# A change to a kernel

A Trainium2 kernel in raw Bass. Each change is traced through the code before it is run; then its result is given, and at the end why.

## The inputs

From the reference program:

~~~python
kernel_name = 'mk_gnn_resnorm_d1_gnn_r8_fbd0d4'
_drawn_inputs = setup_inputs
def setup_inputs(seed: int=0):
    np.random.seed(seed)
    _w = jnp.asarray
    def _rec_inputs():
        import jax
        import jax.numpy as jnp
        _gk = jax.random.key(seed)
        x = -0.0002117 + 1 * jax.random.normal(jax.random.fold_in(_gk, 1), (1250, 1024), jnp.float32)
        src = jax.random.randint(jax.random.fold_in(_gk, 2), (40000,), 0, 1250, jnp.int32)
        dst = jnp.minimum((1250 * jax.random.uniform(jax.random.fold_in(_gk, 3), (40000,)) ** 2.0).astype(jnp.int32), 9999)
        _o = jnp.argsort(dst, stable=True)
        src = src[_o]
        dst = dst[_o]
        return (x, src, dst)
    x, src, dst = _rec_inputs()
    def _L0_gnn_setup():
        import jax, jax.numpy as jnp
        import numpy as np
        N_NODES = 3125
        N_EDGES = 50000
        D = 1024
        def _sage_layer(h, edge_src, edge_dst, deg_inv, W_self, W_neigh, b):
            msg = h[edge_src]
            agg = jax.ops.segment_sum(msg, edge_dst, num_segments=h.shape[0])
            mean = agg * deg_inv[:, None]
            return h @ W_self + mean @ W_neigh + b
        key = jax.random.key(seed)
        ks = jax.random.split(key, 8)
        s = 1.0 / np.sqrt(D)
        return {'x': jax.random.normal(ks[0], (N_NODES, D), dtype=jnp.float32), 'edge_src': jax.random.randint(ks[1], (N_EDGES,), 0, N_NODES, dtype=jnp.int32), 'edge_dst': jax.random.randint(ks[2], (N_EDGES,), 0, N_NODES, dtype=jnp.int32), 'W_self0': jax.random.normal(ks[3], (D, D), dtype=jnp.float32) * s, 'W_neigh0': jax.random.normal(ks[4], (D, D), dtype=jnp.float32) * s, 'b0': jnp.zeros((D,), dtype=jnp.float32), 'W_self1': jax.random.normal(ks[5], (D, D), dtype=jnp.float32) * s, 'W_neigh1': jax.random.normal(ks[6], (D, D), dtype=jnp.float32) * s, 'b1': jnp.zeros((D,), dtype=jnp.float32)}
    _L0_gnn_all = _L0_gnn_setup()
    _L0_gnn_in = {k: v for k, v in _L0_gnn_all.items() if k in ('W_self0', 'W_neigh0', 'b0', 'W_self1', 'W_neigh1', 'b1')}
    del _L0_gnn_all
    return {'x': x, 'src': src, 'dst': dst, 'L0_gnn_W_self0': _L0_gnn_in['W_self0'], 'L0_gnn_W_neigh0': _L0_gnn_in['W_neigh0'], 'L0_gnn_b0': _L0_gnn_in['b0'], 'L0_gnn_W_self1': _L0_gnn_in['W_self1'], 'L0_gnn_W_neigh1': _L0_gnn_in['W_neigh1'], 'L0_gnn_b1': _L0_gnn_in['b1']}
def setup_inputs(seed=0):
    import zlib
    import numpy as np
    out = dict(_drawn_inputs(seed))
    spreads = {'L0_gnn_b0': (0.0, 0.1), 'L0_gnn_b1': (0.0, 0.1)}
    factors = {}
    for name, (base, spread) in spreads.items():
        noise = np.random.default_rng([zlib.crc32(name.encode()), seed]).standard_normal(out[name].shape)
        drawn = base * np.exp(spread * noise) if base else spread * noise
        out[name] = jnp.asarray(drawn.astype(out[name].dtype))
    for name, factor in factors.items():
        out[name] = (out[name] * factor).astype(out[name].dtype)
    return out
~~~

## The kernel

This version passes the check below. Parts that the changes do not touch are left out, as marked.

~~~python
from contextlib import ExitStack
import concourse.bass as bass
from concourse import mybir
ALU = mybir.AluOpType
ACT = mybir.ActivationFunctionType
AX = mybir.AxisListType
F32 = mybir.dt.float32
F16 = mybir.dt.float16
BF16 = mybir.dt.bfloat16
I32 = mybir.dt.int32
U16 = mybir.dt.uint16
RMAX = bass.bass_isa.ReduceOp.max
P = 128
WIN = 14
CK = 2
GR = 2
RING = 4
HOT = 8
LOT = 8
def gnn_kernel(nc, x, src, dst, Wn0, Ws0, b0, Wn1, Ws1, b1, out):
    N, D = x.shape
    E = src.shape[0]
    TP = 128
    EP = 125
    JT = -(-N // TP)
    NP = JT * TP
    LAST = N - (JT - 1) * TP
    KT = D // P
    HD = D // 2
    GE = CK * EP
    GC = GR * CK
    NG = E // GE
    NWIN = CK * -(-N // (CK * WIN))
    NPAD = NP
    HN = JT * WIN
    NB = NG * CK
    assert JT == 10 and 4 * NP <= 5120
    assert TP == P and NWIN % CK == 0 and NWIN * WIN <= NPAD and D == P * KT and E == GE * NG and HD <= 512 and CK * HN <= 512
    CH = [420, 420, N - 840]
    CO = [0, 420, 840]
    CD = [420, 420, NP - 840]
    DEG = (6, 7, 2)
    SELF = (4, 5, 3)
    BLK = JT * P
    RE = GR * GE
    NR = NG // GR
    HR = NR // CK
    HW = NWIN // CK
    SPREAD = (GC + 2) * NR + GR + GC + GC - 1
    GT = 8
    AHEAD = 2
    IT = JT // 2
    KEPT = KT - 1
    FIRST = GT * (JT - AHEAD)
    MORE = 3 * GT
    NEXT = NG - GT - (KEPT - 1) // 2 * MORE - FIRST
# ... lines 57 to 63 stand in the diff
    ORDER7 = [(0, 1), (0, 2), (1, 1), (1, 2)]
    for pair in range(IT):
        ORDER7 += [(pair, m) for m in ((5, 6, 3, 7, 2) if pair == IT - 1 else (5, 6, 3, 7) if pair == 0 else
                                       (6, 3, 7) if pair == 1 else (2, 5, 6, 3, 7))]
        ORDER7 += [(pair + 1, 1 if pair else 5)] if pair < IT - 1 else []
        ORDER7 += [(pair, 4)]
    AT7 = {pm: e for e, pm in enumerate(ORDER7)}
    NP7 = len(ORDER7)
    SUMS = {5: 0, 6: 1, 3: 2, 7: 3}
    SUM7 = [(phase, p, m) for phase in range(2) for p, m in ORDER7 if m in SUMS]
    KEEP7 = [pm for pm in ORDER7 if pm[1] in (1, 5, 6)]
    MADE7 = [pm for pm in ORDER7 if pm[1] in (2, 3, 7, 4)]
    MADE3 = [pm for pm in ORDER7 if pm[1] in (2, 3, 7)]
    ROW7 = {}
    for pair in range(IT):
        ROW7[AT7[pair, 3 if pair < IT - 1 else 2]] = 2 * pair
        ROW7[AT7[pair, 4]] = 2 * pair + 1
    TORDER = (1, 2, 3, 7, 5, 6, 4)
    STEP7 = ((0, 1), (2, 3), (4, 5, 6), ())
    START7 = 4
    def behind(e):
        return {0: (4,), 1: (5,), 2: (6, 7), 3: (8, 9), 4: (10, 11)}.get(e, (e + ITEMS,) if e + ITEMS < NP7 else ())
    TILES_B = [t for p in range(1, IT) for t in (p, p + IT)] + [0, IT]
    assert GT == KT == HOT == LOT and NR * RE == E and NP7 == ITEMS * IT and len(TORDER) == ITEMS
    def groups_of(t):
        if isinstance(t, int) and t < AHEAD:
            return 0, 0
        return GT * t - AHEAD * GT, GT
    def at(s0, g, n):
        return (s0 + g if isinstance(s0, int) else g) % n
    assert groups_of(JT - 1)[0] + groups_of(JT - 1)[1] == FIRST
    with ExitStack() as ctx:
        def sb(name, shape, dt):
            return ctx.enter_context(nc.sbuf_tensor(name, shape, dt))
        def sem(name):
            return ctx.enter_context(nc.semaphore(name))
        xz = sb("xz", [P, 2 * JT * D], F16)
        zh = sb("zh", [P, KT + 1, 2, BLK], F16)
        wn = sb("wn", [P, KT + 1, 2, D], F16)
        ws = sb("ws", [P, KT + 1, 2, D], F16)
        A = sb("A", [P, JT, NPAD], U16)
        scratch = sb("scratch", [P, 5120], F16)
        lohot = sb("lohot", [P, HOT, CK, P], F16)
        table = sb("table", [P, 5, GR * CK, NR], F32)
        basebc = sb("basebc", [P, NB], F32)
        base_i = sb("base_i", [1, NB], I32)
        iota_lo = sb("iota_lo", [P, P], F16)
        iota_q = sb("iota_q", [P, HN], F16)
        ident = sb("ident", [P, P], F32)
        ones = sb("ones", [P, P], F32)
        ones16 = sb("ones16", [P, P], F16)
        dinvT = sb("dinvT", [P, JT], F32)
        b0c = sb("b0c", [P, KT], F32)
        b0h = sb("b0h", [P, KT], F32)
        mx = sb("mx", [P, 5 * KT + 16], F32)
        hsq = sb("hsq", [P, 3 * KT], F32)
        S = sb("S", [P, 64], F32)
        nwin_i = sb("nwin_i", [1, 2], I32)
        SG = sb("SG", [P, 3, GC], F32)
        fl = sb("fl", [P, 8], F32)
        st = sb("st", [P, 4, 4], F32)
        eps = sb("eps", [P, 1], F32)
        ln = sb("ln", [P, 2, 4], F32)
        hstat = sb("hstat", [P, 2, 7], F32)
        ps = ctx.enter_context(nc.psum_tensor("ps", [P, 8, 512], F32))
        xT = [xz[:, i * KT * NP:(i + 1) * KT * NP].rearrange("p (k n) -> p k n", k=KT) for i in range(2)]
        zflat = zh[:].rearrange("p k h n -> p (k h n)")
        xraw = zflat[:, 0:2 * JT * D].bitcast(F32).rearrange("p (j d) -> p j d", j=JT)
        lo, q, hi, dcol, inside = (table[:, i] for i in range(5))
        wrapped = inside.rearrange("p b g -> p (b g)")
        dinvbc = table[:].rearrange("p a k g -> p (a k g)")[:, 0:NP]
        AF = A[:].bitcast(F16)
        A32 = A[:].bitcast(I32)
        QH = HOT * CK * HN
        qhot = scratch[:, 0:QH].rearrange("p (s c n) -> p s c n", s=HOT, c=CK)
        QS = RING * CK * HN
        stage = scratch[:, QH:QH + QS].bitcast(U16).rearrange("p (s c j w) -> p s c j w", s=RING, c=CK, j=JT)
        stage32 = scratch[:, QH:QH + QS].bitcast(I32).rearrange("p (s c j w) -> p s c j w", s=RING, c=CK, j=JT)
        asum = scratch[0:TP, 0:4 * NPAD].rearrange("p (j n) -> p j n", j=4)
        pre = scratch[:, 0:2 * 3 * 420].bitcast(F32).rearrange("p (n c) -> p n c", n=3)
        H = [zflat[:, 2 * k * BLK:2 * (k + 1) * BLK].bitcast(F32) for k in range(KT)]
        Hq = [zflat[:, 2 * HK * q * BLK:2 * HK * (q + 1) * BLK].bitcast(F32).rearrange("p (k n) -> p k n", k=HK)
# ... lines 146 to 148 left out
        WSCUT = 4 * HK * HD
        z1 = [wnflat[:, 0:JT * D].rearrange("p (j d) -> p j d", j=JT),
              wsflat[:, WSCUT:WSCUT + JT * D].rearrange("p (j d) -> p j d", j=JT)]
        Tm = {m: (xz[:, i * WSCUT // 2:(i + 1) * WSCUT // 2] if i < 5 else
                  wsflat[:, (i - 5) * WSCUT // 2:(i - 4) * WSCUT // 2]).rearrange("p (k a d) -> p k a d", k=HK, a=2)
              for i, m in enumerate((1, 2, 4, 5, 6, 7, 3))}
        ring = [wnflat[:, JT * D + i * D:JT * D + (i + 1) * D].rearrange("p (k a n) -> p k a n", k=HK, a=2)
# ... lines 156 to 193 left out
        def bank(b, n=2):
# ... lines 195 to 225 left out
        diag_spread = sem("diag_spread")
# ... lines 227 to 234 left out
        panel_ready = sem("panel_ready")
        high_ready = sem("high_ready")
# ... lines 237 to 239 left out
        A_ready = sem("A_ready")
# ... lines 241 to 249 left out
        hsq_done = sem("hsq_done")
# ... lines 251 to 277 left out
        t_low = sem("t_low")
# ... lines 279 to 298 left out
        def low_part(eng, name, k):
            n = SPLIT.index(name)
# ... lines 301 to 310 left out
        def load_raw(eng, phase, u):
            slot, k = u % 2, u % HK
            if phase == 0 and 2 <= u < HK + 2:
                eng.wait_ge(max_done, 2 * (u - 1))
            elif u >= HK + 2:
                eng.wait_ge(t_low, ITEMS * (HK * phase + u - HK - 1))
            d = (Wn1, Ws1)[phase]
            for q in range(2):
                eng.dma_start(wraw[phase][slot][:, q, :], d[(HK * q + k) * P:(HK * q + k + 1) * P, :]).then_inc(
                    raw_in[slot], 16)
        def raw_landed(eng, phase, u):
            eng.wait_ge(raw_in[u % 2], 32 * ((HK // 2) * phase + u // 2 + 1))
# ... lines 323 to 333 left out
        def operand(p, m):
            lo, up = slice(p * P, (p + 1) * P), slice((p + IT) * P, (p + IT + 1) * P)
            if m in SUMS:
                return sums[SUMS[m]].rearrange("p (k n) -> p k n", k=HK)
            return Hq[0][:, :, lo] if m == 1 else Hq[1][:, :, lo if m == 2 else up]
        def load_slices(eng, turn, start, width):
            for j in range(JT):
                if not (isinstance(turn, int) and turn == 0 and j < 2):
                    eng.wait_ge(rest_used, JT * turn + j - 1)
                eng.dma_start(slices[:, j % 2, 0:width], rest[:, j, bass.ds(start, width)]).then_inc(rest_in[j % 2], 16)
        def slice_in(eng, turn, j):
            eng.wait_ge(rest_in[j % 2], 16 * (turn * (JT // 2) + j // 2 + 1))
# ... lines 346 to 351 left out
        def _(sp):
# ... lines 353 to 369 left out
            nwin = sp.value_load(nwin_i[0:1, 0:1], min_val=1, max_val=NWIN)
            with sp.If(nwin > 1):
# ... lines 372 to 377 left out
            for f in range(KT):
                with sp.If(nwin > 1):
                    for n in range(3):
                        load_slices(sp, UNITS + 3 * f + n, CO[n], CH[n])
                for u in {0: (2, 3), 1: (4, 5), 3: (6,), 5: (7,)}.get(f, ()):
                    load_raw(sp, 0, u)
                for k in {1: (1,), 2: (2, 3), 3: (4,), 4: (5,), 5: (6, 7)}.get(f, ()):
# ... lines 385 to 393 left out
            def tile_slices(n):
                with sp.If(nwin > 1):
                    load_slices(sp, TILES + n, TILES_B[n] * TP, TP)
            sp.wait_ge(product_done, NP7)
            for u in range(HK, HK + 2):
# ... lines 399 to 404 left out
            for n in range(JT - 2):
                sp.wait_ge(y_ready, 2 * n + 2)
                sp.dma_start(partial[TILES_B[n]], xres[n % 2]).then_inc(part_out[n % 2], 16)
                for u in {1: (6,), 3: (7,)}.get(n, ()):
# ... lines 409 to 434 left out
        def _(pool):
# ... lines 436 to 440 left out
            link(pool.memset(ones[:], 1.0))
            link(pool.memset(ones16[:], 1.0))
            link(pool.affine_select(out=ident[:], in_=ones[:], compare_op=ALU.is_equal, fill=0.0, base=0,
# ... lines 444 to 452 left out
            nwin = pool.value_load(nwin_i[0:1, 0:1], min_val=1, max_val=NWIN)
# ... lines 454 to 480 left out
            with pool.If(nwin > 1):
                for turn in range(CK):
                    with pool.Fori(0 if turn else 1, HW) as w:
                        with pool.Fori(0, NG // RING) as i:
                            for r in range(RING):
                                add((w + turn * HW) * NG + RING * i + r, r, False,
                                    [(w + (turn + k) % CK * HW) * (WIN // 2) for k in range(CK)])
# ... lines 488 to 500 left out
        def _(pe):
# ... lines 502 to 511 left out
                    pe.wait_ge(counts_copied, s - banks + 1)
                for k in range(CK):
                    ins = pe.matmul(ps[0:TP, 8 - banks + r, k * HN:(k + 1) * HN], lohot[0:EP, slot, k, :],
                                    qhot[0:EP, slot, k, :], start=True, stop=True)
                ins.then_inc(counts_ready, 1)
            def gram(k):
                pe.wait_ge(w_in[k // 2], 16)
                for m in range(k, k + 2):
                    top = raw(ws, m).rearrange("p k d -> p (k d)").bitcast(BF16).rearrange(
                        "p (f c t) -> p f c t", f=KT, t=2)
                    for f in range(KT):
                        ins = pe.matmul(ps[:, 4, 0:P], top[:, f, :, 1], top[:, f, :, 1],
                                        start=(m == 0 and f == 0), stop=(m == KT - 1 and f == KT - 1))
                if k == KT - 2:
                    ins.then_inc(gram_ready, 1)
            def turn(j):
                pe.wait_ge(x_in[j], 16)
                if j in (1, 2):
                    pe.wait_ge(scale_ready, 1)
                elif j == 3:
                    pe.wait_ge(scale_ready, 3)
                elif j > 3:
                    pe.wait_ge(panel_out, j - 1)
                for k in range(KT):
                    b, o = divmod(k * P, 512)
                    ins = pe.transpose(ps[:, turned(j) + b, o:o + TP], xraw[0:TP, j, k * P:(k + 1) * P],
                                       ident[0:TP, 0:TP])
                ins.then_inc(panel_ready, 1)
            def spread_diag(m):
                pe.wait_ge(diag_ready, m + 1)
                pe.matmul(ps[:, SPREADS[m], 0:P], ones[:], diags[:, m % 2, :], start=True,
                          stop=True).then_inc(diag_spread, 1)
            turn(0)
            spread_diag(0)
            pe.wait_ge(edges_diag, 1)
            pe.matmul(ps[:, 5, 0:SPREAD], ones[0:NR, :], eb, start=True, stop=True).then_inc(edges_spread, 1)
            gram(0)
            turn(1)
            for k in range(2, KT, 2):
                gram(k)
            spread_diag(1)
            turn(2)
            def first_panel(t, k):
                if k == 0:
                    pe.wait_ge(panel_out, t + 1)
                pe.wait_ge(w_high, k + 1)
                for a, b in ((0, 0), (1, 0), (0, 1)):
                    if b and t == 0:
                        pe.wait_ge(w_low, k + 1)
                    for half in range(2):
                        ins = pe.matmul(ps[0:TP, 2 * t + half, :], xT[a][:, k, t * TP:(t + 1) * TP],
                                        wn[:, k, b, half * HD:(half + 1) * HD],
                                        start=(k == 0 and a == 0 and b == 0), stop=(k == KT - 1 and b == 1))
                if k == KT - 1:
                    ins.then_inc(panel_ready, 1)
            def panel(i, r, lhs, w, layer):
                t = 2 * i + r
                pe.wait_ge(panel_out, (1 + layer) * JT + t - 1)
                if layer == 1 and isinstance(t, int) and t == 1:
                    pe.wait_ge(pre_ready, 3 * KT)
                s0, n = groups_of(t)
                for k in range(KT):
                    if layer == 0:
                        late = KT // 2 if isinstance(t, int) and t == AHEAD else 0
                        for g in range(max(k - late, 0) * n // (KT - late), max(k + 1 - late, 0) * n // (KT - late)):
                            count(s0 + g, at(s0, g, RING), at(s0, g, HOT), RING)
                        if isinstance(t, int) and t == 3 and k == KT - 2:
                            pe.wait_ge(panel_out, JT + 3)
                            pe.wait_ge(diag_ready, 4)
                            pe.matmul(ps[:, 0, 0:2 * P], ones[:], wide, start=True, stop=True).then_inc(
                                diag_spread, 1)
                    elif isinstance(i, int) and t == 0:
                        pe.wait_ge(h_low, 3 * (k + 1))
                        pe.wait_ge(w_low, 2 * KT + k + 1)
                    for a, bs in ((0, (0, 1)), (1, (0,))):
                        for b in bs:
                            for half in range(2):
                                ins = pe.matmul(ps[0:TP, 2 * r + half, :], lhs(a, k, t),
                                                w[:, k, b, half * HD:(half + 1) * HD],
                                                start=(k == 0 and a == 0 and b == 0),
# ... lines 592 to 604 stand in the diff
                pe.wait_ge(scale_ready, 4)
                with pe.Fori(2, IT - 1 + layer) as i:
                    for r in range(2):
                        panel(i, r, lhs, w, layer)
                if layer == 0:
                    for r in range(2):
                        panel(IT - 1, r, lhs, w, layer)
            pe.wait_ge(table_ready, 1)
            nwin = pe.value_load(nwin_i[0:1, 0:1], min_val=1, max_val=NWIN)
            node_tiles(lambda a, k, t: xT[a][:, k, bass.ds(t * TP, TP)], wn, 0)
            def self_part(f, n, b, counts, start, many):
                for k in range(KT):
                    for g in range(start + (KT * n + k) * many // (3 * KT), start + (KT * n + k + 1) * many // (3 * KT)):
                        count(counts + g, g % RING, g % HOT, RING)
                    if isinstance(f, int) and f == 1 and n == 0:
                        pe.wait_ge(w_low, KT + k + 1)
                    for a, h in ((0, 0), (0, 1), (1, 0)):
                        ins = pe.matmul(ps[:, b, 0:CH[n]], ws[:, k, a, bass.ds(f * P, P)],
                                        xT[h][:, k, CO[n]:CO[n] + CH[n]],
                                        start=(k == 0 and a == 0 and h == 0), stop=(k == KT - 1 and a == 1))
                ins.then_inc(self_summed, 1)
            for n in range(3):
                if n == 2:
                    pe.wait_ge(panel_out, 2 * JT)
                self_part(1, n, n, FIRST, 0, NEXT)
            with pe.Fori(1, KT // 2) as v:
                for u in range(2):
                    for n in range(3):
                        pe.wait_ge(self_kept, 6 * v + 3 * u + n - 5)
                        self_part(2 * v + u, n, n, v * MORE + (FIRST + NEXT - MORE), u * MORE // 2, MORE // 2)
            self_part(0, 2, SELF[2], NG - 3 * GT, 0, 3 * GT)
            with pe.If(nwin > 1):
                with pe.Fori(1, nwin) as w:
                    with pe.Fori(0, NG // HOT) as i:
                        for r in range(HOT):
                            count(w * NG + HOT * i + r, r % RING, r, RING)
            pe.wait_ge(counts_copied, nwin * NG)
            for n in range(2):
                self_part(0, n, SELF[n], 0, 0, 0)
            def neighbour_part(f, n, with_rest):
                if not isinstance(f, int):
                    pe.wait_ge(pre_ready, 3 * f + n - 2)
                for j in range(JT):
                    z = [zflat[0:TP, bass.ds((2 * f + 2 + a) * BLK + j * P, P)] for a in range(2)]
                    if with_rest:
                        r = slice_in(pe, UNITS + 3 * f + n, j)
                        for a in range(2):
                            ins = pe.matmul(ps[:, n, 0:CH[n]], z[a], r[:, 0:CH[n]], start=(j == 0 and a == 0),
                                            stop=False)
                        ins.then_inc(rest_used, 1)
                    for a in range(2):
                        ins = pe.matmul(ps[:, n, 0:CH[n]], z[a], AF[0:TP, j, CO[n]:CO[n] + CH[n]],
                                        start=(j == 0 and a == 0 and not with_rest), stop=(j == JT - 1 and a == 1))
                ins.then_inc(unit_ready, 1)
            def degrees_with_rest():
                for n in range(3):
                    for j in range(JT):
                        r = slice_in(pe, n, j)
                        pe.matmul(ps[:, DEG[n], 0:CD[n]], ones16[0:TP, :], r[:, 0:CD[n]], start=(j == 0),
                                  stop=False).then_inc(rest_used, 1)
                        ins = pe.matmul(ps[:, DEG[n], 0:CD[n]], ones16[0:TP, :], AF[0:TP, j, CO[n]:CO[n] + CD[n]],
                                        start=False, stop=(j == JT - 1))
                    ins.then_inc(deg_ready, 1)
            def degrees():
                pe.wait_ge(blocks_summed, 3)
                for n in range(3):
                    for j in range(2):
                        ins = pe.matmul(ps[:, DEG[n], 0:CD[n]], ones16[0:TP, :], asum[:, j, CO[n]:CO[n] + CD[n]],
                                        start=(j == 0), stop=(j == 1))
                    ins.then_inc(deg_ready, 1)
            def neighbours(with_rest):
                pe.wait_ge(self_kept, 3 * KEPT)
                if with_rest:
                    degrees_with_rest()
                    neighbour_part(0, 0, with_rest)
                else:
                    neighbour_part(0, 0, with_rest)
                    degrees()
                neighbour_part(0, 1, with_rest)
                pe.wait_ge(deg_read, 3)
                neighbour_part(0, 2, with_rest)
# ... lines 686 to 691 stand in the diff
                pe.wait_ge(item_low, NP7 * phase + e + 1)
                if phase == 0:
                    if p == 0:
                        pe.wait_ge(t_low, ITEMS * (HK - 1) + TORDER.index(m) + 1)
                    if m == 1 and p >= 2:
                        pe.wait_ge(z_low, max(MADE7.index((p - 2, q)) for q in (2, 3, 7, 4)) + 1)
                    if m in (6, 3, 7):
                        pe.wait_ge(kept_ready, KEEP7.index((p, {6: 1, 3: 5, 7: 6}[m])) + 1)
                    if m == 4:
                        pe.wait_ge(c_made, MADE3.index((p, 7)) + 1)
                else:
                    if m == 1 and p >= 2:
                        pe.wait_ge(y_acc, AT7[p - 2, 4] + 1)
                    if m in (6, 3, 7, 4):
                        pe.wait_ge(y_acc, AT7[p, {6: 1, 3: 5, 7: 6, 4: 7}[m]] + 1)
                if phase == 0 and p == 0 and m in (1, 2, 5):
                    pe.wait_ge(pre_ready, 3 * KT - 2 + b)
                if phase == 1 and p == 1 and m == 1:
                    pe.wait_ge(y_ready, 2 * JT)
                slot = ring[(NP7 * phase + e) % SLOTS]
                for k in range(HK):
                    for a, bs in ((0, (0, 1)), (1, (0,))):
                        for w in bs:
                            ins = pe.matmul(ps[:, b, :], slot[:, k, a, :], Tm[m][:, k, w, :],
# ... lines 716 to 721 stand in the diff
                if n >= 2:
                    pe.wait_ge(y_ready, 2 * n - 2)
                elif n == 1 or with_rest:
                    pe.wait_ge(z_low, 4 * IT)
                if n == 0 and not with_rest:
                    pe.wait_ge(z_low, 4 * (IT - 1))
                if with_rest:
                    for j in range(JT):
                        w = slice_in(pe, TILES + n, j)
                        for b in range(2):
                            for half in range(2):
                                ins = pe.matmul(ps[0:TP, g + half, :], w[:, 0:TP],
                                                z1[b][:, j, half * HD:(half + 1) * HD],
                                                start=(j == 0 and b == 0), stop=False)
                        ins.then_inc(rest_used, 1)
                order = [j for p in range(IT) for j in (p, p + IT)]
                for half, js in (((0, order[:-2]), (1, order[:-2]), (0, order[-2:]), (1, order[-2:])) if n == 0 else
                                 ((0, order), (1, order))):
                    if n == 0 and half == 0 and len(js) == 2:
                        pe.wait_ge(z_low, 4 * IT)
                    for j in js:
                        for b in range(2):
                            ins = pe.matmul(ps[0:TP, g + half, :], AF[0:TP, j, t * TP:(t + 1) * TP],
                                            z1[b][:, j, half * HD:(half + 1) * HD],
                                            start=(j == 0 and b == 0 and not with_rest),
                                            stop=(j == JT - 1 and b == 1))
                    if js[-1] == JT - 1:
                        ins.then_inc(out_ready, 1)
# ... lines 750 to 771 stand in the diff
                act.wait_ge(counts_ready, s + 1)
                if not (isinstance(s, int) and s < RING):
                    act.wait_ge(first_added, s - RING + 1)
                    act.wait_ge(second_added, s - RING + 1)
                    apart(act)
                act.activation(stage[0:TP, r],
                               ps[0:TP, 8 - banks + r % banks, 0:CK * HN].rearrange("p (c j w) -> p c j w", c=CK, j=JT),
                               ACT.Copy).then_inc(counts_copied, 1)
            act.wait_ge(consts_ready, 2)
            def x_sums(j):
                act.wait_ge(x_in[j], 16)
                act.activation(xdump[0:TP], xraw[0:TP, j, :], ACT.Abs,
                               accum_out=mx[0:TP, j:j + 1]).then_inc(sums_done, 1)
                act.wait_ge(sums_done, j + 1)
            def xhigh(j):
                act.wait_ge(panel_ready, j + 1)
                act.activation(xT[0][:, :, j * TP:(j + 1) * TP],
                               bank(turned(j)).rearrange("p (k n) -> p k n", n=P)[:, :, 0:TP],
                               ACT.Copy, scale=c("s_x" if j >= AHEAD else "s_xa")).then_inc(high_ready, 1)
            for j in range(AHEAD):
                x_sums(j)
            act.wait_ge(scale_ready, 1)
            for j in range(AHEAD):
                xhigh(j)
            for j in range(AHEAD, AHEAD + 2):
                x_sums(j)
            def split(name, k):
                n = SPLIT.index(name)
                if name != "wn0":
                    act.wait_ge(w_low, n * KT + k)
                w, wr, _ = WN[name]
                act.activation(w[:, bass.ds(k, 1), 0, :].rearrange("p k d -> p (k d)"),
                               wr[:, bass.ds(k + 1, 1)].rearrange("p k h d -> p (k h d)").bitcast(F32),
                               ACT.Copy, scale=c("s_" + name)).then_inc(w_high, 1)
            def z0out(a, t):
                return zh[0:TP, 1:KT + 1, a, bass.ds(t * P, P)]
            def row_sums(k):
                act.wait_ge(w_in[k // 2], 32)
                act.activation(wn[:, KT, 0, :], raw(ws, k).rearrange("p k d -> p (k d)"), ACT.Abs,
                               accum_out=mx[:, MC["ws0"] + k:MC["ws0"] + k + 1]).then_inc(sums_done, 1)
                act.wait_ge(sums_done, JT + k + 1)
            def panels(i, layer, splits=None, sums={}):
                for r in range(2):
                    t = 2 * i + r
                    s0, n = groups_of(t)
                    for k in sums.get((r, -1), ()):
                        row_sums(k)
                    for g in range(n if layer == 0 else GT):
                        if layer == 0:
                            take(s0 + g, at(s0, g, RING), RING)
                        if splits and g in (1, 5):
                            split(splits, 4 * i - 8 + 2 * r + g // 4)
                        for k in sums.get((r, g), ()):
                            row_sums(k)
                    act.wait_ge(panel_ready, (1 + layer) * JT + t + 1)
                    p = bank(2 * r)[0:TP]
                    if layer == 0:
                        act.activation(z0out(0, t), p.rearrange("p (f c) -> p f c", f=KT), ACT.Copy,
                                       scale=c("zs", TP) if isinstance(t, int) and t < AHEAD else
                                       2.0 ** -13).then_inc(high_ready, 1)
                    else:
                        act.activation(z1[0][:, bass.ds(t, 1), :].rearrange("p j d -> p (j d)"), p, ACT.Copy,
                                       scale=c("s_z1", TP)).then_inc(high_ready, 1)
            act.wait_ge(scale_ready, 2)
            for k in range(KT):
                split("wn0", k)
                for j in {1: (4,), 2: (5,), 3: (6,), 4: (7, 8), 5: (9,)}.get(k, ()):
                    x_sums(j)
            act.wait_ge(scale_ready, 3)
            for j in range(AHEAD, JT):
                xhigh(j)
            panels(0, 0, sums={(1, -1): (0,)})
            panels(1, 0, sums={(0, -1): (1, 2, 3), (0, 1): (4,), (0, 3): (5,), (0, 5): (6,), (0, 7): (7,)})
            act.wait_ge(scale_ready, 4)
            with act.Fori(2, 4) as i:
                panels(i, 0, "ws0")
            panels(4, 0)
            act.wait_ge(cs_ready, 1)
            def keep(m, counts, start, many):
                for n in range(3):
# ... lines 852 to 863 left out
            nwin = act.value_load(nwin_i[0:1, 0:1], min_val=1, max_val=NWIN)
            with act.If(nwin > 1):
                with act.Fori(1, nwin) as w:
# ... lines 867 to 875 left out
            def squares(v):
                f, n = divmod(v, 3)
                act.wait_ge(h32_ready, v + 1)
                if v:
                    act.wait_ge(hsq_done, v)
                act.activation(ps[:, 7, 0:CH[n]], H[f][:, CO[n]:CO[n] + CH[n]], ACT.Square,
                               accum_out=hsq[:, v:v + 1]).then_inc(hsq_done, 1)
            def t_item(phase, k, i):
                m = TORDER[i]
                if i == 0:
                    raw_landed(act, phase, HK + k)
                if m in (7, 5, 6, 4):
                    act.wait_ge(t_sum, 4 * (HK * phase + k) + (7, 5, 6, 4).index(m) + 1)
                act.activation(Tm[m][:, k, 0, :], factor(phase, k, m), ACT.Copy,
                               scale=c(("s_wn1", "s_ws1")[phase])).then_inc(t_high, 1)
            def item(phase, e):
                p, m = ORDER7[e]
                g = NP7 * phase + e
                if g >= SLOTS:
                    act.wait_ge(product_done, g - SLOTS + 1)
                if m in SUMS:
                    act.wait_ge(sum_made, SUM7.index((phase, p, m)) + 1)
                act.activation(ring[g % SLOTS][:, :, 0, :], operand(p, m), ACT.Copy).then_inc(item_high, 1)
            def weight_sums(phase, k, dump):
                raw_landed(act, phase, k)
                m = MC[("wn1", "ws1")[phase]] + 2 * k
                for q in range(2):
                    act.activation(dump, wraw[phase][k % 2][:, q, :], ACT.Abs,
                                   accum_out=mx[:, m + q:m + q + 1]).then_inc(max_done, 1)
                    act.wait_ge(max_done, 2 * (HK * phase + k) + q + 1)
# ... lines 906 to 912 left out
            for f in range(KT):
                for n in range(3):
# ... lines 915 to 918 left out
                    for k in {(0, 0): (0,), (0, 1): (1,), (0, 2): (2,), (1, 0): (3,)}.get((f, n), ()):
# ... lines 920 to 924 left out
                    if (f, n) == (KT - 2, 2):
                        act.wait_ge(h32_ready, 3 * HK)
# ... lines 927 to 931 left out
                    for i in STEP7[q % 4] if 0 <= q < 4 * HK else ():
                        t_item(0, q // 4, i)
            def z_item(i):
# ... lines 935 to 938 left out
                else:
                    act.wait_ge(c_made, MADE3.index((p, m)) + 1)
                if i == 0:
                    act.wait_ge(scale_ready, 6)
                act.activation(z1[0][:, t, half], ps[:, 3 * (p % 2), :] if m == 4 else made[MADE3.index((p, m)) % 2],
# ... lines 944 to 947 left out
            for e in range(NP7):
                p, m = ORDER7[e]
                if m in (1, 5, 6):
                    act.wait_ge(product_done, e + 1)
                    if p:
                        act.wait_ge(c_made, MADE3.index((p - 1, {1: 2, 5: 7, 6: 3}[m])) + 1)
                    act.activation(kept[{1: 0, 5: 1, 6: 2}[m]], ps[:, 3 * (p % 2) + (2 if m == 5 else 0), :],
                                   ACT.Copy).then_inc(kept_ready, 1)
                else:
                    z_item(MADE7.index((p, m)))
# ... lines 958 to 960 left out
            for k in range(HK):
                for i in range(ITEMS):
                    t_item(1, k, i)
            act.wait_ge(t_low, 2 * ITEMS * HK)
            for e in range(ITEMS):
# ... lines 966 to 998 left out
            for e in range(NP7):
                p, m = ORDER7[e]
                if e + ITEMS < NP7:
                    item(1, e + ITEMS)
# ... lines 1003 to 1016 left out
        def _(dve):
# ... lines 1018 to 1058 left out
            def spread_max(name, m):
                dve.wait_ge(diag_spread, m + 1)
# ... lines 1061 to 1120 left out
            def scale(name):
                n = ORDER.index(name)
# ... lines 1123 to 1177 left out
            def max_ws0(g):
# ... lines 1179 to 1186 left out
                if g == 7:
                    dve.wait_ge(diag_spread, 4)
# ... lines 1189 to 1226 left out
            nwin = dve.value_load(nwin_i[0:1, 0:1], min_val=1, max_val=NWIN)
            with dve.If(nwin > 1):
                with dve.Fori(1, nwin) as w:
# ... lines 1230 to 1244 left out
            dve.wait_ge(first_added, nwin * NG)
            dve.wait_ge(second_added, nwin * NG)
            apart(dve)
            with dve.If(nwin > 1):
# ... lines 1249 to 1255 left out
            dve.tensor_copy(AF[0:TP], A[0:TP]).then_inc(A_ready, 1)
            dve.wait_ge(A_ready, 1)
# ... lines 1258 to 1281 left out
            def t_sum4(phase, k, i):
                w = wraw[phase][k % 2]
                if i == 0:
                    raw_landed(dve, phase, HK + k)
                    if phase and not k:
                        dve.wait_ge(item_low, NP7)
                    if k:
                        dve.wait_ge(t_low, ITEMS * (HK * phase + k))
                else:
                    dve.wait_ge(t_sum, 4 * (HK * phase + k) + i)
# ... lines 1292 to 1294 left out
            def s_sum(phase, e):
# ... lines 1296 to 1298 left out
                i = SUM7.index((phase, p, m))
                lo, up = slice(p * P, (p + 1) * P), slice((p + IT) * P, (p + IT + 1) * P)
                if i >= 4:
                    w, v, _ = SUM7[i - 4]
                    dve.wait_ge(item_low, NP7 * w + AT7[v, m] + 1)
                if phase == 0 and p == 0 and m == 7:
                    dve.wait_ge(t_low, ITEMS * HK)
                if m in (6, 3):
                    dve.wait_ge(sum_made, SUM7.index((phase, p, {6: 5, 3: 6}[m])) + 1)
# ... lines 1308 to 1312 left out
            def t_lows(phase, k, some):
                for i in some:
                    m = TORDER[i]
                    dve.wait_ge(t_high, ITEMS * (HK * phase + k) + i + 1)
                    dve.scalar_tensor_tensor(Tm[m][:, k, 1, :], factor(phase, k, m), c(("s_wn1", "s_ws1")[phase]),
                                             Tm[m][:, k, 0, :], ALU.mult, ALU.subtract).then_inc(t_low, 1)
            def item_lows(phase, e):
                p, m = ORDER7[e]
                g = NP7 * phase + e
# ... lines 1322 to 1331 left out
            for f in range(KT):
                for n in range(3):
# ... lines 1334 to 1341 left out
                    if (f, n) == (1, 1):
                        dve.wait_ge(max_done, 2 * HK)
# ... lines 1344 to 1354 left out
                    elif 1 <= u <= 4 * HK:
                        t_lows(0, (u - 1) // 4, STEP7[(u - 1) % 4])
                    if u % 4 == 0 and 0 <= u < 4 * HK:
# ... lines 1358 to 1363 left out
            def h_scale():
                dve.wait_ge(diag_spread, 5)
# ... lines 1366 to 1369 left out
            def z_low_part(i):
# ... lines 1371 to 1373 left out
                dve.scalar_tensor_tensor(z1[1][:, t, half], ps[:, 3 * (p % 2), :] if m == 4 else
                                         made[MADE3.index((p, m)) % 2], c("s_z1"), z1[0][:, t, half],
                                         ALU.mult, ALU.subtract).then_inc(z_low, 1)
            for e in range(NP7):
                p, m = ORDER7[e]
                if m in (2, 3, 7):
                    b = 3 * (p % 2) + {2: 1, 3: 2, 7: 0}[m]
                    dve.wait_ge(product_done, e + 1)
                    dve.wait_ge(kept_ready, KEEP7.index((p, {2: 1, 3: 6, 7: 5}[m])) + 1)
                    i = MADE3.index((p, m))
                    if i >= 2:
                        dve.wait_ge(z_low, MADE7.index(MADE3[i - 2]) + 1)
# ... lines 1386 to 1390 left out
                if (p, m) in MADE7:
                    i = MADE7.index((p, m))
# ... lines 1393 to 1416 left out
            for n in range(JT):
# ... lines 1418 to 1420 left out
                if n < 2 * HK and n % 2 == 0:
                    for i in range(4):
                        t_sum4(1, n // 2, i)
                if n < 2 * HK and n % 2 == 1:
                    t_lows(1, n // 2, range(ITEMS))
                if n == 2 * HK - 1:
                    dve.wait_ge(t_low, 2 * ITEMS * HK)
                    for e in range(ITEMS):
                        s_sum(1, e)
                if n == JT - 2:
                    for e in range(ITEMS):
# ... lines 1432 to 1469 left out
            for e in range(NP7):
                p, m = ORDER7[e]
                if e + ITEMS < NP7:
                    s_sum(1, e + ITEMS)
                if e == NP7 - 1:
# ... lines 1475 to 1485 left out
                dve.wait_ge(product_done, NP7 + e + 1)
# ... lines 1487 to 1495 left out
                if e + ITEMS < NP7:
                    item_lows(1, e + ITEMS)
                if e and e - 1 in ROW7 and e < NP7 - 1:
# ... lines 1499 to 1527 left out
~~~

## The check

Each version is built for the chip and then run in the instruction-level simulator with its race detector on. The run must end, and the outputs must be finite and agree with the reference within bounds. A version can fail by a data race, a semaphore race, a deadlock, NaN or inf, wrong values, a read of memory that it has not written, or a refusal by the build. The simulator fills memory that was never written with NaN and refuses most reads of bytes that still belong to an earlier tile.

## Change 1, to the kernel above

~~~diff
--- before.py
+++ after.py
@@ -57,7 +57,7 @@
     assert NEXT == 2 * GT
     SAME = 7
     SPREADS = (2, 5, 5)
-    TURN = (6, 7, 8, 9, 11, 12, 13)
+    TURN = {12: (3,), 13: (4, 5), 14: (6, 7, 8, 9)}
     HK = KT // 2
     ITEMS = 7
     SLOTS = 8
@@ -592,13 +592,13 @@
                                                 stop=(k == KT - 1 and a == 1))
                 ins.then_inc(panel_ready, 1)
             def node_tiles(lhs, w, layer):
-                order = [(t, k) for k in range(KT - 2) for t in range(2)] + [(0, KT - 2), (0, KT - 1),
-                                                                            (1, KT - 2), (1, KT - 1)]
+                order = [(t, k) for k in range(KT - 2) for t in range(2)] + [(0, KT - 2), (1, KT - 2),
+                                                                            (0, KT - 1), (1, KT - 1)]
                 for e, (t, k) in enumerate(order):
-                    if e == TURN[0]:
+                    if e == 10:
                         spread_diag(2)
-                    if e in TURN:
-                        turn(3 + TURN.index(e))
+                    for j in TURN.get(e, ()):
+                        turn(j)
                     first_panel(t, k)
                 for t in range(AHEAD, 4):
                     panel(t // 2, t % 2, lhs, w, layer)
@@ -686,6 +686,11 @@
                 with pe.Fori(1, KT) as f:
                     for n in range(3):
                         neighbour_part(f, n, with_rest)
+            pe.wait_ge(A_ready, 1)
+            with pe.If(nwin < 2):
+                neighbours(False)
+            with pe.Else():
+                neighbours(True)
             def product(phase, e):
                 p, m = ORDER7[e]
                 b = 3 * (p % 2) + {1: 0, 6: 0, 7: 0, 4: 0, 2: 1, 5: 2, 3: 2}[m]
@@ -716,6 +721,11 @@
                                             start=(m in (1, 2, 5) and k == 0 and a == 0 and w == 0),
                                             stop=(k == HK - 1 and a == 1), skip_group_check=True)
                 ins.then_inc(product_done, 1)
+            for e in range(NP7):
+                product(0, e)
+                if e == 1:
+                    pe.wait_ge(hsq_done, 3 * KT)
+                    pe.matmul(ps[:, 6, 0:3 * KT], ones[:], hsq[:], start=True, stop=True).then_inc(diag_spread, 1)
             def tile(n, with_rest):
                 t = TILES_B[n]
                 g = 6 if n % 2 == 0 else 3
@@ -750,22 +760,13 @@
             def tiles(with_rest):
                 for n in range(JT):
                     tile(n, with_rest)
-            def aggregation_to_end(with_rest):
-                neighbours(with_rest)
-                for e in range(NP7):
-                    product(0, e)
-                    if e == 1:
-                        pe.wait_ge(hsq_done, 3 * KT)
-                        pe.matmul(ps[:, 6, 0:3 * KT], ones[:], hsq[:], start=True, stop=True).then_inc(diag_spread, 1)
-                tiles(with_rest)
-                pe.wait_ge(t_low, 2 * ITEMS * HK)
-                for e in range(NP7):
-                    product(1, e)
-            pe.wait_ge(A_ready, 1)
             with pe.If(nwin < 2):
-                aggregation_to_end(False)
+                tiles(False)
             with pe.Else():
-                aggregation_to_end(True)
+                tiles(True)
+            pe.wait_ge(t_low, 2 * ITEMS * HK)
+            for e in range(NP7):
+                product(1, e)
         @block.scalar
         def _(act):
             def take(s, r, banks):
~~~

### Trace

1. The diff, hunk by hunk.
 - Hunk 1: `TURN` becomes a dict from order position to a tuple of x tiles. It sets when PE transposes tiles 3..9.
 - Hunk 2: in `node_tiles`, `order` swaps positions 13 and 14, `spread_diag(2)` moves to e=10, and the turns move to e=12, 13, 14. Touched: banks 0..3 (first panels), bank 5 (`SPREADS[2]`), the `turned(j)` banks, `panel_ready`, `diag_spread`; waits on `x_in`, `panel_out`, `scale_ready`, `diag_ready`, `w_high`, `w_low`.
 - Hunk 3: the wait on `A_ready` and an If/Else holding only `neighbours` move up, before `product` is defined.
 - Hunk 4: the phase-0 products and the `hsq` matmul become straight code after that If/Else.
 - Hunk 5: `aggregation_to_end` goes; a second If/Else holds only `tiles`, and the phase-1 products follow it.

2. Enumerating `order` with KT=8: e=0..11 are (0,0),(1,0),...,(0,5),(1,5). Before, e=12..15 were (0,6),(0,7),(1,6),(1,7). After, they are (0,6),(1,6),(0,7),(1,7). Each (t,k) occurs once, k ascends for each t, k=0 carries `start`, and k=7 carries `stop` and the increment. The two tiles accumulate in banks 0,1 and 2,3, so swapping (0,7) with (1,6) mixes no zero regions. All sixteen products survive.

3. Are all tiles turned, in order? `turn(0)`, `turn(1)` and `turn(2)` precede `node_tiles`. The dict gives 3 at e=12, 4 and 5 at e=13, 6,7,8,9 at e=14. All ten appear once, ascending. `TURN.get(e, ())` handles the other positions. No other printed use of `TURN` as a tuple appears.

4. Does `panel_ready` still mean what ACT expects? ACT's `xhigh(j)` waits `panel_ready >= j+1`, and layer 0's `panels` waits `JT + t + 1`, that is 11 for tile 0 and 12 for tile 1. PE increments for the ten turns, the last four at e=14 ahead of that position's product; then (0,7) at e=14 gives 11 and (1,7) at e=15 gives 12. Had (0,7) stayed at e=13 it would have taken the seventh count, with only turns 0..5 issued, and ACT would have mistaken it for tile 6. The swap avoids exactly that. The Trainium skill's TensorE page states that matmuls complete in program order, so the count identifies the producer.

5. Is xraw overwritten while a turn still reads it? `xraw` lies in `zflat`, and `z0out` writes `zh`. The first `z0out` waits for `panel_ready` 11, after `turn(9)`. ACT has itself finished every `x_sums` by then. This closes on that count.

6. PSUM under the turns. `spread_diag(2)` writes bank 5 after `diag_ready >= 3`. `turn(3)` waits `scale_ready >= 3`, and e=10 still precedes e=12, so the spread-then-turn order holds as before. For j>3, `turn(j)` waits `panel_out >= j-1`: turn 4 on 3, turn 5 on 4, turn 9 on 8. Tile j-2 is therefore evacuated before tile j is written, whatever e is. The body of `turned` is left out, but the waits are inside `turn` and unchanged, so banks are guarded relative to the readers. The remaining question is whether a turn shares a bank with an open first panel. Those use banks 0..3 from e=0 in both versions. Turns 3..9 already ran between first-panel products, while both panels were open, at old e=6..13. The same set of banks coexists now.

7. Do back-to-back turns hang? At e=13, `turn(4)` needs tile 2 evacuated. ACT reaches `xhigh(2)` after `scale_ready` 3, and its data came from `turn(2)`. `turn(5)` needs tile 3, supplied by `turn(3)` at e=12. At e=14, `turn(6)` needs tile 4 (turn 4), `turn(7)` tile 5, `turn(8)` tile 6 (turn 6, just issued), `turn(9)` tile 7 (turn 7). Each awaited tile was turned two calls earlier on PE, so the chain closes on PE and ACT.

8. Does the later `spread_diag(2)` form a cycle? Before it, PE now runs e=0..9, needing `w_high >= 5` and, from tile 0's k=4, `w_low >= 5`; the old place needed 3. ACT's printed order issues all eight `split("wn0", k)` after `scale_ready` 2 and before its wait on `scale_ready` 3; its interleaved `x_sums` wait only on `x_in` and on their own counter. So `w_high` reaches 8 without any further PE work. `w_low` comes from `low_part`, whose engine and position are left out. If its k=3 or 4 call sat behind `spread_max` for m=2 on the same engine, PE and that engine would block. The printed lines show no such placement.

9. The same question for the turns. `turn(3)` now follows (1,5), needing `w_low >= 6`, where it used to need 3. `turn(4)` follows (0,6), needing 7. A low-part engine that evacuates x tile 3 before wn0's sixth low part would stall, because tile 3 needs `turn(3)`. Those lines are also left out. What is printed favours the order: ACT puts all wn0 splits before `xhigh(2)`, so every wn0 high half is available ahead of tile 2. A producer that follows ACT's order completes `w_low` 8 first and never waits for turn 3. This stays the main open point.

10. Does ACT or `panel` downstream depend on the old timing? Panel 0's evacuation now begins after e=14 instead of e=13; ACT then runs `row_sums(0)`, gated by `w_in`. PE's `panel` for t=2 waits `panel_out >= JT + 1`, which comes after (0,7). `panel` t=3 holds the `wide` spread, waiting `diag_ready` 4, and `diag_spread` still counts 0,1,2 before it. No reversal.

11. Hunks 3 to 5: the sequence on either branch. Old: `A_ready`, neighbours, 25+ products of phase 0 with the `hsq` matmul after e=1, tiles, `t_low` wait, phase-1 products. NP7 is ITEMS*IT = 35. New: the same sequence, with the branch entered twice. `product` takes only `(phase, e)` and does not use `with_rest`, so taking it out of the branch changes no instruction. The `hsq` matmul still follows `product(0, 1)` with `hsq_done >= 24`, and its `diag_spread` increment is the fifth, matching `h_scale`'s wait of 5.

12. Are names and values in place? `neighbours` is defined before its If; `product` before its loop; `tile` and `tiles` before the second If. `nwin` comes from `value_load` on PE, already used in an If, a Fori and a wait, and nothing rewrites it. Both conditions test the same `nwin < 2`, so neighbours and tiles take the same branch. The sync engine's `load_slices` calls under `nwin > 1` therefore still match PE's `slice_in` and `rest_used` counts.

13. Do accumulation groups cross the new branch boundaries? `neighbour_part` ends with `stop=(j == JT - 1 and a == 1)`, both degree variants end with a stop, and `tile` stops at j=9, last in its `order` list. Every group opens and closes inside one branch. Products keep adding to a bank across items, but all 35 lie in straight code.

14. Weighing. The second half is a refactor with the same dynamic sequence. In the first half, counts, transposes, bank guards and the xraw overlay all close. The riskiest change is holding turns 3..9 until `w_low` 6 and 7, with the low-part schedule not printed; a deadlock is the only fault left possible. ACT's order, all wn0 splits before `xhigh(2)`, and the swap that keeps `panel_ready` exact, both support a pass. The forecast is that the version passes.

Verdict before the run: it passes the check (chance of passing: 79 in 100).

### Result

The version passed the check. It also gave the right result on a Trainium2 chip.

## Why change 1 passed

A near version failed with a data race:

~~~text
PsumBankConflict: PSUM bank conflict (core 0): Activation READ(ps) and the earlier PE WRITE(ps) both use PSUM bank 6, partitions 0-31, and nothing orders them: the earlier instruction is PE instruction #212 and engine Activation is only synchronized with PE instructions through #208.
Prior Instruction I-2038 :  PE Matmult out=[dt.float32@ps_set+3456:[[4096, 128], [1, 128]]] in=[dt.float32@ident_set:[[128, 128], [1, 128]], dt.float32@zh_set+6528:[[11520, 128], [1, 128]]] start_tensor_calc=True stop_tensor_calc=True is_transpose=True tile_size=(128, 128) tile_position=(0, 0) 
[cut]
~~~

From that version to this one:

~~~diff
--- before.py
+++ after.py
@@ -593,6 +593,6 @@
                 ins.then_inc(panel_ready, 1)
             def node_tiles(lhs, w, layer):
-                order = [(t, k) for k in range(KT - 2) for t in range(2)] + [(0, KT - 2), (0, KT - 1),
-                                                                            (1, KT - 2), (1, KT - 1)]
+                order = [(t, k) for k in range(KT - 2) for t in range(2)] + [(0, KT - 2), (1, KT - 2),
+                                                                            (0, KT - 1), (1, KT - 1)]
                 for e, (t, k) in enumerate(order):
                     if e == 10:
~~~

ACT identifies PE's results only by a count: `xhigh(j)` waits `panel_ready` at j + 1, and every `turn(j)` and the k = 7 call of each `first_panel` adds one. So all ten turns must be issued before (0, 7). `TURN` puts turns 6 to 9 at position 14, ahead of that position's `first_panel`. The new order holds (1, 6) at position 13 and (0, 7) at 14, so the turns give 1 to 10, (0, 7) gives 11 and (1, 7) gives 12, as `panels` expects with `JT + t + 1`.

The near version has (0, 7) at position 13. Turns 0 to 5 had given 6, so (0, 7) gave 7, the count `xhigh(6)` awaits. The message fits: the write at `ps_set+3456` is 384 past the start of bank 6, and its input `zh_set+6528` is 6 × 1024 + 3 × 128, so it is the k = 3 transpose of `turn(6)`. It is #212 and ACT is ordered only through #208, likely the last product of (0, 7). The reader is likely `xhigh(6)`. The deciding rule, that the count must name its producer, comes from the code and the message; the TensorE page's in-order completion makes the count usable.

The trace in hindsight. The forecast was right. Step 4 decided it: it counts 11 and 12 for the two panels and predicts the near version's fault, (0, 7) taking "the seventh count, with only turns 0..5 issued". Steps 8 and 9 rested on the left-out lines that make `w_low`, and step 9's "A producer that follows ACT's order" was a guess; step 6 lacked the body of `turned`. The simulator's pass and the separate correct chip run settle that the later `spread_diag(2)` and turns caused no deadlock in those runs, and that moving the products out of the branch kept the result.

To carry over. When work that increments a shared counter is regrouped, recount which instruction supplies each value that a consumer waits for; here every transpose had to be issued before the first panel's closing increment of `panel_ready`.
